# A change to a kernel

A Trainium2 kernel in Tile for eight cores. Each change is traced through the code before it is run; then its result is given, and at the end why.

## The inputs

From the reference program:

~~~python
kernel_name = 'mk_conv_preact_d2_conv_nchw256_4bc721'
~~~

The reference program's inputs, by name, type and shape, before any split over the cores:

~~~text
x: bfloat16 [8, 256, 64, 64]
L0_conv_w_qkv: bfloat16 [768, 256, 1, 1]
L0_conv_w_dw: bfloat16 [768, 1, 5, 5]
L0_conv_w_pw: bfloat16 [768, 8, 1, 1]
L0_conv_w_proj: bfloat16 [256, 512, 1, 1]
L1_conv_weight: bfloat16 [256, 256, 3, 3]
L1_conv_bias: bfloat16 [256]
~~~

## The kernel

This version passes the check below.

~~~python
import numpy as np
import ml_dtypes
import concourse.bass as bass
from concourse import mybir
from concourse.libnrt import PhysicalAddress
from concourse.replica_groups import get_dma_mask_from_physical, logical_to_physical_core_id
BF = mybir.dt.bfloat16
F16 = mybir.dt.float16
F32 = mybir.dt.float32
ALU = mybir.AluOpType
ACTF = mybir.ActivationFunctionType
E = mybir.EngineType
GN_EPS = 1e-5
ATT_EPS = 1e-15
POOLY = (2, 5)
def input_shard_spec():
    return {"x": (("core_a", "core_b", "hbm"), None, None, None)}
def _constants():
    p = np.arange(128)
    parts = []
    offs = {}
    def put(name, a):
        full = np.zeros((128, a.shape[1]), np.float32)
        full[: a.shape[0]] = a
        offs[name] = (sum(q.shape[1] for q in parts), a.shape[1])
        parts.append(full)
    put("ident", np.eye(128))
    gA = (p // 64) * 8 + p % 8
    put("mask1", (gA[:, None] == gA[None, :]).astype(np.float32))
    put("mask2", ((p[:, None] // 32 == p[None, :] // 32) & (p[:, None] % 4 == p[None, :] % 4)).astype(np.float32))
    put("sel2", (p[:, None] // 4 == np.arange(32)[None, :]).astype(np.float32))
    c64 = np.arange(64)
    put("selA", (c64[None, :] % 16 == gA[:, None]).astype(np.float32))
    put("selB", (c64[None, :] % 16 == p[:, None] // 8).astype(np.float32))
    for kind, g in enumerate((gA, p // 8)):
        for par in range(2):
            put(f"bc{kind}{par}", (p[:, None] % 32 == 16 * par + g[None, :]).astype(np.float32))
    q = np.arange(64)
    e = [((q[:, None] == q[None, :] // 8) & (q[None, :] % 8 == d)).astype(np.float32) for d in range(8)]
    s = [(q[:, None] == 8 * o + q[None, :] // 8).astype(np.float32) for o in range(8)]
    c2 = np.concatenate(e + s, 1).astype(ml_dtypes.bfloat16)
    cb = np.concatenate(parts, 1).astype(ml_dtypes.bfloat16)
    g8 = (p[:, None] // 8 == p[None, :] // 8).astype(np.float32) / 8
    s2 = (p[:, None] // 4 == np.arange(32)[None, :]).astype(np.float32)
    cf = np.concatenate([g8, s2], 1).astype(np.float32)
    return cb, offs, cf, c2
def kernel(tc, ins, outs):
    nc = tc.nc
    x, out = ins["x"], outs[0]
    wq_d, wd_d, wp_d = ins["L0_conv_w_qkv"], ins["L0_conv_w_dw"], ins["L0_conv_w_pw"]
    wj_d, w3_d, b3_d = ins["L0_conv_w_proj"], ins["L1_conv_weight"], ins["L1_conv_bias"]
    cb, offs, cf, c2 = _constants()
    cb_d = nc.inline_tensor(cb, name="cbf16")
    cf_d = nc.inline_tensor(cf, name="cf32")
    c2_d = nc.inline_tensor(c2, name="c2bf16")
    I32 = mybir.dt.int32
    alt = [0]
    def evac(o, i, relu=False, eng=None):
        if eng is None:
            alt[0] += 1
            eng = "v" if alt[0] % 2 else "s"
        if eng == "v":
            if relu:
                nc.vector.tensor_scalar(o, i, 0.0, None, ALU.max)
            else:
                nc.vector.tensor_copy(o, i)
        else:
            nc.scalar.activation(o, i, ACTF.Relu if relu else ACTF.Copy)
    keep = tc.sbuf_pool(name="keep", bufs=1)
    with keep as kp:
        CB = kp.tile([128, cb.shape[1]], BF, name="CB")
        CF = kp.tile([128, cf.shape[1]], F32, name="CF")
        xt = kp.tile([128, 2, 64, 64], BF, name="xt")
        W3 = kp.tile([128, 2, 9, 256], F16, name="W3")
        bias = kp.tile([128, 2], F32, name="bias")
        b16 = kp.tile([128, 2], BF, name="b16")
        WX = kp.tile([128, 4, 256], BF, name="WX")
        WPA = kp.tile([128, 2, 256], BF, name="WPA")
        WPB = kp.tile([128, 8, 256], BF, name="WPB")
        DEN = kp.tile([128, 4, 2, 32], BF, name="DEN")
        epsA = kp.tile([128, 1], F32, name="epsA")
        st1 = kp.tile([128, 2, 5, 6], F32, name="st1")
        sa1 = kp.tile([128, 2, 2], F32, name="sa1")
        mv1 = kp.tile([128, 2, 2], F32, name="mv1")
        st2 = kp.tile([128, 2, 2, 8], F32, name="st2")
        def C(name):
            o, w = offs[name]
            return CB[:, o:o + w]
        def xload(eng, kt, hf):
            eng.dma_start(out=xt[:, kt, hf * 16:(hf + 1) * 16, :], in_=x[0, kt * 128:(kt + 1) * 128, hf * 16:(hf + 1) * 16, :])
        xload(nc.scalar, 0, 3)
        xload(nc.sync, 0, 0)
        xload(nc.scalar, 0, 2)
        for kt, hf in ((0, 1), (1, 0), (1, 3), (1, 2), (1, 1)):
            xload(nc.sync, kt, hf)
        nc.vector.memset(epsA[:], ATT_EPS)
        nc.gpsimd.memset(DEN[:], 0.0)
        G1 = CF[:, 0:128]
        G4K = kp.tile([128, 128], F32, name="G4K")[:]
        def group_norm_affine(ps, w, sums, tag, n):
            nc.tensor.matmul(ps, lhsT=w, rhs=sums, start=True, stop=True)
            sm = kp.tile([128, 12], F32, name=f"sm{tag}")
            t, v, y, nm = (sm[:, 2 * i:2 * i + n] for i in (2, 3, 4, 5))
            g = sm[:, 0:2 * n]
            nc.vector.tensor_copy(g, ps)
            nc.vector.tensor_tensor(t, g[:, 0:n], g[:, 0:n], ALU.mult)
            nc.vector.scalar_tensor_tensor(v, g[:, n:2 * n], GN_EPS, t, ALU.add, ALU.subtract)
            nc.vector.tensor_scalar(v, v, GN_EPS, None, ALU.max)
            nc.vector.tensor_scalar(y.bitcast(I32), v.bitcast(I32), 1, None, ALU.logical_shift_right)
            nc.vector.tensor_scalar(y.bitcast(I32), y.bitcast(I32), -1, 0x5F375A86, ALU.mult, ALU.add)
            for _ in range(2):
                nc.vector.tensor_tensor(t, y, y, ALU.mult)
                nc.vector.scalar_tensor_tensor(t, t, -0.5, v, ALU.mult, ALU.mult)
                nc.vector.scalar_tensor_tensor(y, t, 1.5, y, ALU.add, ALU.mult)
            return g[:, 0:n], y, nm
        cwp = tc.sbuf_pool(name="cw", bufs=1, side="right")
        cw = cwp.__enter__()
        with tc.sbuf_pool(name="ph1", bufs=1) as p1, tc.sbuf_pool(name="big", bufs=10) as bg, \
                tc.psum_pool(name="ps", bufs=1) as pp:
            def pa(name):
                return pp.tile([128, 2, 512], F32, name=name, tag="pa", bufs=2)
            def pb(name, dt=F32):
                return pp.tile([128, 512 if dt == F32 else 1024], dt, name=name, tag="pb", bufs=4)
            def big(name, shape, dt=BF):
                return bg.tile(shape, dt, name=name, tag="big")
            WqT = cw.tile([128, 2, 6, 128], BF, name="WqT")
            WT = cw.tile([128, 48, 5, 8, 4], BF, name="WT")
            D = [cw.tile([128, 8, 8, 68], BF, name=f"D{i}") for i in range(4)]
            w3n = p1.tile([128, 256, 9], BF, name="w3n")
            dwT = cw.tile([128, 48, 5, 4], BF, name="dwT")
            pwT = cw.tile([128, 48, 8], BF, name="pwT")
            S = {}
            blocks = [(0, 0), (0, 1), (1, 0), (2, 0), (1, 1), (2, 1)]
            for b in blocks:
                S[b] = big(f"S{b[0]}{b[1]}", [128, 8, 8, 68])
            X = big("X", [128, 4386])
            Y = big("Y", [128, 4386])
            wqn = X[:, 0:1536].rearrange("p (t i) -> p t i", t=6)
            dw8 = X[0:8, 1536:3936].rearrange("p (s g e) -> p s g e", s=3, g=32)
            wjb = Y[:, 0:2048].rearrange("p (t f r) -> p t f r", t=2, r=4)
            CB2 = Y[0:64, 2048:3072].rearrange("p (t f) -> p t f", f=64)
            pwn = Y[0:32, 3072:3264]
            pT = Y[0:64, 3264:3360].rearrange("p (s g) -> p s g", s=3)
            wjn = Y[:, 3360:4384].rearrange("p (t f) -> p t f", t=2)
            Q = {}
            def midx(s, h):
                return s * 2 + h
            nc.gpsimd.dma_start(out=CB[:, 0:128], in_=cb_d[:, 0:128])
            nc.gpsimd.dma_start(out=CF[:], in_=cf_d[:, :])
            nc.sync.dma_start(out=wqn, in_=wq_d[:, :, 0, 0].rearrange("(t p) i -> p t i", p=128))
            nc.sync.dma_start(out=pwn, in_=wp_d[:, :, 0, 0].rearrange("(g f) c -> g (f c)", f=24))
            nc.sync.dma_start(out=CB2, in_=c2_d[:, :].rearrange("p (t f) -> p t f", f=64))
            dw5 = wd_d[:, 0, :, :].rearrange("(g s c) a b -> s c g (a b)", s=3, c=8)
            for s in range(3):
                nc.sync.dma_start(out=dw8[:, s], in_=dw5[s])
            nc.sync.dma_start(out=CB[:, 128:], in_=cb_d[:, 128:])
            nc.sync.dma_start(out=wjn, in_=wj_d[:, :, 0, 0].rearrange("(t p) f -> p t f", p=128))
            nc.sync.dma_start(out=b16[:], in_=b3_d[:].rearrange("(t p) -> p t", p=128))
            w3v = w3_d[:].rearrange("(t p) i a b -> t p (i a b)", p=128)
            nc.sync.dma_start(out=w3n[:].rearrange("p i a -> p (i a)"), in_=w3v[0])
            for b in blocks:
                v = S[b][:].rearrange("p r k x -> p (r k) x")
                nc.gpsimd.memset(v[:, :, 0:2], 0.0)
                nc.gpsimd.memset(v[:, :, 66:68], 0.0)
            for i, t in enumerate(D):
                nc.gpsimd.memset(t[:, :, 7 * (i % 2), :], 0.0)
            sink = p1.tile([128, 1536], BF, name="sink")[:]
            nc.gpsimd.tensor_scalar(G4K, G1, 1.0 / 4096, None, ALU.mult)
            order = tc.manual_schedule(engines={E.Activation, E.DVE, E.PE, E.SP})
            order.__enter__()
            nc.scalar.activation(sink[:, 0:1], epsA[:], ACTF.Ln)
            for kt in range(2):
                xin = xt[:, kt, 40:64, :].rearrange("p a b -> p (a b)")
                nc.scalar.activation(sink[:], xin, ACTF.Copy, scale=1.0 / 4096, accum_out=sa1[:, 0, kt:kt + 1])
                nc.scalar.activation(sink[:], xin, ACTF.Square, scale=1.0 / 64, accum_out=sa1[:, 1, kt:kt + 1])
            for (kt, c) in ((0, 0), (0, 1), (0, 2), (0, 3), (0, 4), (1, 0), (1, 1), (1, 4), (1, 2), (1, 3)):
                nc.vector.bn_stats(st1[:, kt, c, :], xt[:, kt, c * 8:(c + 1) * 8, :].rearrange("p a b -> p (a b)"))
                if (kt, c) == (1, 2):
                    nc.vector.bn_aggr(mv1[:, :, 0], st1[:, 0].rearrange("p a b -> p (a b)"))
            nc.vector.bn_aggr(mv1[:, :, 1], st1[:, 1].rearrange("p a b -> p (a b)"))
            msq = kp.tile([128, 2], F32, name="msq")
            nc.vector.tensor_tensor(msq[:], mv1[:, 0, :], mv1[:, 0, :], ALU.mult)
            nc.vector.tensor_tensor(mv1[:, 1, :], mv1[:, 1, :], msq[:], ALU.add)
            sums1 = kp.tile([128, 4], F32, name="sums1")
            nc.vector.scalar_tensor_tensor(sums1[:], mv1[:].rearrange("p a k -> p (a k)"), 5.0 / 8, sa1[:].rearrange("p a k -> p (a k)"), ALU.mult, ALU.add)
            ps1 = pb("gnps")
            mu, rs, nm = group_norm_affine(ps1[:, 0:4], G1, sums1[:], "1", 2)
            xn = [big(f"xn{kt}", [128, 8, 8, 64]) for kt in range(2)]
            for rp in range(4):
                for kt in range(2):
                    xv = xt[:, kt].rearrange("p (k r) x -> p k (r x)", r=8)[:, :, rp * 128:(rp + 1) * 128]
                    nc.vector.tensor_scalar(xn[kt][:].rearrange("p k r x -> p k (r x)")[:, :, rp * 128:(rp + 1) * 128], xv, mu[:, kt:kt + 1], rs[:, kt:kt + 1], ALU.subtract, ALU.mult)
            for kt in range(2):
                t = pb("tq", BF)
                for ti in range(6):
                    nc.tensor.transpose(t[:, ti * 128:(ti + 1) * 128], wqn[:, ti, kt * 128:(kt + 1) * 128], C("ident"))
                v = t[:, 0:768].rearrange("p (g q s c) -> p s g c q", g=4, q=8, s=3)
                w = WqT[:, kt].rearrange("p m (g c q) -> p (m g) c q", g=2, c=8)
                for s in range(3):
                    evac(w[:, s * 4:s * 4 + 4], v[:, s], eng="s")
            t = pb("tpt", BF)
            for s in range(3):
                nc.tensor.transpose(t[0:64, s * 32:s * 32 + 32], pwn[:, s * 64:s * 64 + 64], C("ident")[0:32, 0:32])
            evac(pT.rearrange("p s g -> p (s g)"), t[0:64, 0:96], eng="s")
            t = pb("tpw")
            for o in range(8):
                for gp in range(2):
                    nc.tensor.matmul(t[gp * 64:gp * 64 + 64, o * 48:o * 48 + 48].rearrange("p (m q) -> p m q", q=8), lhsT=CB2[:, 8 + o, :], rhs=pT.rearrange("p s (h g q) -> p g (s h) q", h=2, g=2)[:, gp], start=True, stop=True)
            evac(pwT[:].rearrange("p i o -> p o i"), t[:, 0:384].rearrange("p (o i) -> p o i", o=8), eng="s")
            dwv = dw8.rearrange("p s (h g q) (a b) -> p g (s h) q a b", h=2, g=2, a=5)
            for ry in range(4):
                t = pb("tdw")
                for gp in range(2):
                    for dy in range(5):
                        nc.tensor.matmul(t[gp * 64:gp * 64 + 64, 0:240].rearrange("p (m q x) -> p m q x", m=6, q=8), lhsT=CB2[0:8, ry + dy, :], rhs=dwv[:, gp, :, :, dy, :], start=(dy == 0), stop=(dy == 4))
                evac(dwT[:, :, :, ry], t[:, 0:240].rearrange("p (i x) -> p i x", i=48), eng="s")
            for m0_ in (0, 16, 32):
                for dx in range(5):
                    (nc.vector if m0_ == 0 else nc.gpsimd).tensor_tensor(WT[:, m0_:m0_ + 16, dx, :, :], dwT[:, m0_:m0_ + 16, dx, None, :].to_broadcast([128, 16, 8, 4]), pwT[:, m0_:m0_ + 16, :, None].to_broadcast([128, 16, 8, 4]), ALU.mult)
            def qkv(s, h):
                m = midx(s, h)
                for rp in range(4):
                    t = pa("qk")
                    for r2 in range(2):
                        for kt in range(2):
                            nc.tensor.matmul(t[:, r2, :].rearrange("p (k x) -> p k x", k=8), lhsT=WqT[:, kt, m, :], rhs=xn[kt][:, :, 2 * rp + r2, :], start=(kt == 0), stop=(kt == 1))
                    evac(S[s, h][:, 2 * rp:2 * rp + 2, :, 2:66].rearrange("p r k x -> p (r k) x"), t[:].rearrange("p r (k x) -> p (r k) x", k=8))
            qkv(0, 0)
            dq = [0]
            def relayout(s, h, pool=POOLY):
                ds = []
                sv = S[s, h][:].rearrange("p r k x -> p r (k x)")
                for cp in range(2):
                    d = D[dq[0] % 4]
                    dq[0] += 1
                    dv = d[:].rearrange("(i y) g k x -> y i g (k x)", y=8)
                    for yy in range(8):
                        eng = nc.gpsimd if yy in pool else nc.sync
                        if cp == 0:
                            src = sv[:, (yy - 2) % 8]
                            if yy >= 2:
                                eng.dma_start(out=dv[yy], in_=src)
                            else:
                                eng.dma_start(out=dv[yy][:, :, 68:544], in_=src[:, 0:476])
                        else:
                            src = sv[:, (yy + 2) % 8]
                            if yy < 6:
                                eng.dma_start(out=dv[yy], in_=src)
                            else:
                                eng.dma_start(out=dv[yy][:, :, 0:476], in_=src[:, 68:544])
                    ds.append(d)
                return ds
            DD = {}
            DD[0, 0] = relayout(0, 0, ())
            qkv(0, 1)
            DD[0, 1] = relayout(0, 1, ())
            qkv(1, 0)
            qkv(2, 0)
            order.__exit__(None, None, None)
            order = tc.manual_schedule(engines={E.PE, E.SP})
            order.__enter__()
            for ot in range(2):
                nc.gpsimd.tensor_copy(wjb[:, ot], wjn[:, ot, 256:512][:, :, None].to_broadcast([128, 256, 4]))
            for h in range(2):
                t = pb("tj", BF)
                for ot in range(2):
                    src = wjn[:, ot, h * 128:(h + 1) * 128].rearrange("p (g q e) -> p g e q", g=2, q=8)
                    wja = cw.tile([128, 2, 8, 8], BF, name="wja", bufs=2)
                    nc.gpsimd.tensor_copy(wja[:], src)
                    nc.tensor.transpose(t[:, ot * 128:(ot + 1) * 128], wja[:].rearrange("p g a b -> p (g a b)"), C("ident"))
                evac(WPA[:, h, :], t[:, 0:256], eng="s")
            for blk in range(8):
                h, gqh, gp = blk // 4, (blk // 2) % 2, blk % 2
                t = pb("tj2", BF)
                for ot in range(2):
                    c0 = (16 * h + gp * 8 + gqh * 4) * 8
                    nc.tensor.transpose(t[:, ot * 128:(ot + 1) * 128], wjb[:, ot, c0:c0 + 32, :].rearrange("p a b -> p (a b)"), C("ident"))
                evac(WPB[:, blk, :], t[:, 0:256], eng="s")
            A = {}
            def conv5(s, h, last=False):
                m = midx(s, h)
                a = big(f"A{s}{h}", [128, 4, 2, 512])
                A[s, h] = a
                for n in range(4):
                    cp, gqh = (n % 2, n // 2) if last else (n // 2, n % 2)
                    d = DD[s, h][cp]
                    if True:
                        t = pa("c5")
                        for dx in range(5):
                            for j in range(4):
                                for gp in range(2):
                                    nc.tensor.matmul(
                                        t[32 * j:32 * j + 32, gp, :].rearrange("p (k x) -> p k x", k=8),
                                        lhsT=WT[gp * 64:gp * 64 + 64, m * 8 + gqh * 4 + j, dx, :, :].rearrange("p o r -> p (o r)"),
                                        rhs=d[gp * 64:gp * 64 + 64, gqh * 4 + j, :, dx:dx + 64],
                                        start=(dx == 0), stop=(dx == 4))
                        evac(a[:, gqh * 2:gqh * 2 + 2, cp, :], t[:], relu=(s == 0))
                    yield
            def transposed(res, name, src_fn, relu, ones, n):
                w = 129 if ones else 128
                kt_ = big(name, [128, n, w])
                res.append(kt_)
                if ones:
                    nc.gpsimd.memset(kt_[:, :, 128:129], 1.0)
                for c0 in range(0, n, 8):
                    cn = min(8, n - c0)
                    t = pb("tt", BF)
                    for c in range(cn):
                        nc.tensor.transpose(t[:, c * 128:(c + 1) * 128], src_fn(c0 + c), C("ident"))
                    evac(kt_[:, c0:c0 + cn, 0:128], t[:, 0:cn * 128].rearrange("p (c f) -> p c f", f=128), relu=relu)
                    yield
            kcs = p1.tile([128, 16], F32, name="kcs")
            fold_bd = [p1.tile([128, 128], BF, name=f"bd{i}") for i in range(2)]
            fold_t1 = [p1.tile([128, 128], BF, name=f"t1{i}") for i in range(2)]
            def den_weights(i, sel, kc):
                for par in range(2):
                    nc.vector.tensor_scalar(DEN[:, i, par, 16 * par:16 * par + 16], C(sel)[:, 0:16], kc, None, ALU.mult)
            def attn_plain(h):
                def src(s):
                    v = S[s, h][:].rearrange("p r k x -> p (r k x)")
                    return lambda c: v[:, 128 * c:128 * c + 128]
                res = []
                yield from transposed(res, f"kT{h}", src(1), True, False, 34)
                yield from transposed(res, f"vT{h}", src(2), False, True, 34)
                kT, vT = res
                acc = pb("acc")
                for c in range(34):
                    nc.tensor.matmul(acc[:, 0:129], lhsT=kT[:, c, :], rhs=vT[:, c, 0:129], start=(c == 0), stop=(c == 33))
                bd, t1 = fold_bd[h], fold_t1[h]
                nc.vector.tensor_tensor(bd[:], acc[:, 0:128], C("mask1"), ALU.mult)
                kc = kcs[:, h:h + 1]
                nc.vector.tensor_copy(kc, acc[:, 128:129])
                den_weights(h, "selA", kc)
                yield
                t = pb("ft")
                nc.tensor.matmul(t[:, 0:128], lhsT=bd[:], rhs=C("ident"), start=True, stop=True)
                nc.scalar.activation(t1[:], t[:, 0:128], ACTF.Copy)
                yield
                t = pb("fw")
                nc.tensor.matmul(t[:, 0:256], lhsT=t1[:], rhs=WPA[:, h, :], start=True, stop=True)
                nc.scalar.activation(WX[:, h, :], t[:, 0:256], ACTF.Copy)
                yield
            AT = {}
            def agg_src(s, h):
                v = A[s, h][:].rearrange("p b c f -> p b (c f)")
                return lambda i: v[:, i // 8, (i % 8) * 128:(i % 8) * 128 + 128]
            def agg_k(h):
                AT[h] = []
                yield from transposed(AT[h], f"kTa{h}", agg_src(1, h), True, False, 32)
            def agg_v(h):
                yield from transposed(AT[h], f"vTa{h}", agg_src(2, h), False, True, 32)
            def agg_fold(h):
                kT, vT = AT[h]
                kq = pb("kq")
                bd = p1.tile([128, 4, 128], BF, name="bda", bufs=1)
                kc = kcs[:, 2 + h * 4:6 + h * 4]
                for b2 in range(2):
                    acc = pb("acc").rearrange("p (b f) -> p b f", b=2)
                    for b in range(2):
                        for c in range(8):
                            i = (2 * b2 + b) * 8 + c
                            nc.tensor.matmul(acc[:, b, 0:129], lhsT=kT[:, i, :], rhs=vT[:, i, 0:129], start=(c == 0), stop=(c == 7))
                    nc.vector.tensor_copy(kc[:, 2 * b2:2 * b2 + 2], acc[:, :, 128])
                    nc.vector.tensor_tensor(bd[:, 2 * b2:2 * b2 + 2], acc[:, :, 0:128], C("mask2")[:, None, :].to_broadcast([128, 2, 128]), ALU.mult)
                    yield
                for blk in range(4):
                    nc.tensor.matmul(kq[blk * 32:blk * 32 + 32, 0:1], lhsT=CF[:, 128:160], rhs=kc[:, blk:blk + 1], start=True, stop=True)
                t = pb("ft")
                for blk in range(4):
                    nc.tensor.matmul(t[:, blk * 32:blk * 32 + 32], lhsT=bd[:, blk], rhs=C("sel2"), start=True, stop=True)
                t1 = fold_t1[h]
                kd = kcs[:, 10 + h:11 + h]
                nc.vector.tensor_copy(kd, kq[:, 0:1])
                den_weights(2 + h, "selB", kd)
                nc.scalar.activation(t1[:], t[:, 0:128], ACTF.Copy)
                yield
                t = pb("fw")
                for blk in range(4):
                    nc.tensor.matmul(t[blk * 32:blk * 32 + 32, 0:256], lhsT=t1[:, blk * 32:blk * 32 + 32], rhs=WPB[:, h * 4 + blk, :], start=True, stop=True)
                nc.scalar.activation(WX[:, 2 + h, :], t[:, 0:256], ACTF.Copy)
                yield
            def q_back(h):
                Q[h] = big(f"Q{h}", [128, 8, 512])
                v = A[0, h][:].rearrange("(q y) b c f -> y b q c f", y=4)
                for blk in range(4):
                    for ry in range(4):
                        dst = Q[h][blk * 32:blk * 32 + 32, :, :].rearrange("p (c y) f -> y p c f", c=2)[ry]
                        (nc.sync if ry % 2 else nc.gpsimd).dma_start(out=dst, in_=v[ry, blk])
            def w3_prep(ot):
                for kt in range(2):
                    for t0, tn in ((0, 5), (5, 4)):
                        t = pb("t3", BF)
                        for tp in range(tn):
                            nc.tensor.transpose(t[:, tp * 128:(tp + 1) * 128], w3n[:, kt * 128:(kt + 1) * 128, t0 + tp], C("ident"))
                        nc.vector.tensor_scalar(W3[:, kt, t0:t0 + tn, ot * 128:(ot + 1) * 128], t[:, 0:tn * 128].rearrange("p (c f) -> p c f", f=128), 65504.0, -65504.0, ALU.min, ALU.max)
                        yield
            def attn_out_weights(i):
                h, kind = i % 2, i // 2
                q = [S[0, h][:, r, :, 2:66] if kind == 0 else Q[h][:, r, :].rearrange("p (k x) -> p k x", k=8) for r in range(8)]
                den = pb("den")
                for par in range(2):
                    for ct in range(4):
                        nc.tensor.matmul(den[32 * ct:32 * ct + 32, :].rearrange("p (k x) -> p k x", k=8), lhsT=DEN[:, i, par, :], rhs=q[2 * ct + par], start=(par == 0), stop=(par == 1))
                lnt = p1.tile([128, 512], F32, name="lnt", bufs=1)
                rec = p1.tile([128, 512], BF, name="rec", bufs=2)
                nc.scalar.activation(lnt[:], den[:], ACTF.Ln, bias=epsA[:, 0:1])
                nc.scalar.activation(rec[:], lnt[:], ACTF.Exp, scale=-1.0)
                if i == 3:
                    yield
                yield
                for par in range(2):
                    for ct in range(4):
                        r = 2 * ct + par
                        t = pb("bc")
                        nc.tensor.matmul(t[:], lhsT=C(f"bc{kind}{par}")[32 * ct:32 * ct + 32], rhs=rec[32 * ct:32 * ct + 32, :], start=True, stop=True)
                        if ct % 2:
                            c = p1.tile([128, 512], BF, name="bcs", bufs=2)
                            nc.scalar.activation(c[:], t[:], ACTF.Copy)
                            nc.vector.tensor_tensor(q[r], c[:].rearrange("p (k x) -> p k x", k=8), q[r], ALU.mult)
                        else:
                            nc.vector.tensor_tensor(q[r], t[:].rearrange("p (k x) -> p k x", k=8), q[r], ALU.mult)
                    yield
            def relu_q(h):
                v = S[0, h][:].rearrange("p r k x -> p (r k x)")
                nc.vector.tensor_scalar(v, v, 0.0, None, ALU.max)
            def run(*gens):
                gens = list(gens)
                while gens:
                    gens = [g for g in gens if next(g, 0) != 0]
            def chain(*gens):
                for g in gens:
                    yield from g
            def some(g, n):
                for _ in range(n):
                    if next(g, 0) == 0:
                        return
                    yield
            qkv(1, 1)
            qkv(2, 1)
            run(conv5(0, 0))
            DD[1, 0] = relayout(1, 0)
            q_back(0)
            run(conv5(0, 1), w3_prep(0))
            DD[2, 0] = relayout(2, 0)
            q_back(1)
            nc.sync.dma_start(out=w3n[:].rearrange("p i a -> p (i a)"), in_=w3v[1])
            run(attn_plain(0))
            relu_q(0)
            p1s = attn_plain(1)
            run(conv5(1, 0), some(p1s, 5))
            DD[1, 1] = relayout(1, 1)
            run(conv5(2, 0), p1s)
            DD[2, 1] = relayout(2, 1)
            relu_q(1)
            run(chain(agg_k(0), agg_v(0)), attn_out_weights(0))
            run(conv5(1, 1), chain(agg_fold(0), attn_out_weights(1)))
            run(conv5(2, 1, last=True), chain(agg_k(1), attn_out_weights(2)))
            run(agg_v(1))
            nc.scalar.activation(sink[:, 0:1], epsA[:], ACTF.Ln)
            w31 = w3_prep(1)
            run(agg_fold(1), chain(some(iter(()), 1), some(w31, 2)))
            cwp.__exit__(None, None, None)
            xpp = tc.sbuf_pool(name="xpp", bufs=1, side="right", reuse_waits="tile")
            xp = xpp.__enter__().tile([128, 2, 66, 68], F16, name="xp")
            for kt in range(2):
                nc.gpsimd.memset(xp[:, kt, 0, :], 0.0)
                nc.gpsimd.memset(xp[:, kt, 65, :], 0.0)
                nc.gpsimd.memset(xp[:, kt, 1:65, 0:2], 0.0)
                nc.gpsimd.memset(xp[:, kt, 1:65, 66:68], 0.0)
            rhs = [[S[0, 0][:, r, :, 2:66], S[0, 1][:, r, :, 2:66], Q[0][:, r, :], Q[1][:, r, :]] for r in range(8)]
            aow3 = attn_out_weights(3)
            PJ = {}
            def proj_mm(r, ot, i):
                if i == 0:
                    if PJ.get(ot, (None, 2))[1] == 2:
                        PJ[ot] = [pa("pj"), 0]
                    PJ[r, ot] = PJ[ot][0][:, PJ[ot][1], :]
                    PJ[ot][1] += 1
                t = PJ[r, ot]
                nc.tensor.matmul(t.rearrange("p (k x) -> p k x", k=8) if i < 2 else t, lhsT=WX[:, i, ot * 128:(ot + 1) * 128], rhs=rhs[r][i], start=(i == 0), stop=(i == 3))
            def proj_out(r, ot):
                t = PJ[r, ot]
                xv = xt[:, ot].rearrange("p (k r) x -> p r k x", r=8)[:, r]
                nc.vector.scalar_tensor_tensor(xv, t.rearrange("p (k x) -> p k x", k=8), 1.0, xv, ALU.mult, ALU.add, accum_out=st2[:, 0, ot, r:r + 1])
                nc.scalar.activation(sink[:, 0:512].rearrange("p (k x) -> p k x", k=8), xv, ACTF.Square, accum_out=st2[:, 1, ot, r:r + 1])
            def proj(r, ot):
                for i in range(4):
                    proj_mm(r, ot, i)
                proj_out(r, ot)
            fin = []
            def norm2(kt, ps2=None):
                sums2 = kp.tile([128, 2], F32, name=f"sums2{kt}")
                nc.vector.tensor_reduce(sums2[:], st2[:, :, kt, :], mybir.AxisListType.X, ALU.add)
                ps2 = pb("gnps2") if ps2 is None else ps2
                mu, rs, nm = group_norm_affine(ps2[:, 0:2], G4K, sums2[:], f"2{kt}", 1)
                def dve(r0, r1):
                    nc.vector.tensor_scalar(xp[:, kt, 1 + r0:1 + r1, 2:66], xt[:, kt, r0:r1, :], mu, rs, ALU.subtract, ALU.mult)
                dve(0, 9)
                dve(9, 17)
                def rest():
                    nc.vector.scalar_tensor_tensor(nm, mu, -1.0, rs, ALU.mult, ALU.mult)
                    dve(17, 33)
                    for r0, r1 in ((33, 49), (49, 64)):
                        nc.scalar.activation(xp[:, kt, 1 + r0:1 + r1, 2:66], xt[:, kt, r0:r1, :], ACTF.Identity, scale=rs, bias=nm)
                fin.append(rest)
            rows = (0, 2, 4, 6, 1, 3, 5, 7)
            def first_parts():
                for r in rows[:4]:
                    for i in range(3):
                        proj_mm(r, 0, i)
                    yield
            run(aow3, first_parts(), w31)
            for r in rows[:4]:
                proj_mm(r, 0, 3)
                proj_out(r, 0)
            for r in rows[4:]:
                proj(r, 0)
            order.__exit__(None, None, None)
            order = tc.manual_schedule(engines={E.PE, E.DVE})
            order.__enter__()
            for r in rows[:3]:
                proj(r, 1)
            norm2(0)
            for r in rows[3:]:
                proj(r, 1)
            fin[0]()
        with tc.sbuf_pool(name="ph2", bufs=1, reuse_waits="tile") as p2, tc.psum_pool(name="ps2", bufs=1, reuse_waits="tile") as pp:
            rc = p2.tile([128, 7, 8, 2, 512], BF, name="rc")
            ost = p2.tile([128, 8, 2, 512], BF, name="ost")
            units = [(c, 0, 2) for c in range(7)] + [(7, 0, 1), (7, 1, 2)]
            T = {}
            def conv3(u, kt):
                c, o0, o1 = units[u]
                if kt == 0:
                    T[u] = pp.tile([128, 2, 512], F32, name="c3", tag="pa", bufs=3)
                for ot in range(o0, o1):
                    for tp in range(9):
                        dy, dx = tp // 3, tp % 3
                        nc.tensor.matmul(T[u][:, ot, :].rearrange("p (a b) -> p a b", a=8), lhsT=W3[:, kt, tp, ot * 128:(ot + 1) * 128], rhs=xp[:, kt, 8 * c + dy:8 * c + dy + 8, 1 + dx:65 + dx], start=(kt == 0 and tp == 0), stop=(kt == 1 and tp == 8))
            conv3(0, 0)
            norm2(1, pp.tile([128, 512], F32, name="gnps3", tag="pb", bufs=1))
            fin[1]()
            conv3(1, 0)
            conv3(0, 1)
            order.__exit__(None, None, None)
            nc.vector.tensor_copy(bias[:], b16[:])
            with tc.collective(replica_groups=[list(range(8))], shared_outs=[rc[:]], sems=len(units)) as cc:
                for u, (c, o0, o1) in enumerate(units):
                    if u > 1:
                        conv3(u, 0)
                    if u > 0:
                        conv3(u, 1)
                    t = T[u]
                    q16 = p2.tile([128, 2, 512], F16, name="q16", bufs=2)
                    for ot in range(o0, o1):
                        nc.vector.tensor_scalar(q16[:, ot], t[:, ot], 65504.0, -65504.0, ALU.min, ALU.max)
                        nc.vector.scalar_tensor_tensor(ost[:, c, ot, :], q16[:, ot, :], bias[:, ot:ot + 1], xt[:, ot, 8 * c:8 * c + 8, :].rearrange("p a b -> p (a b)"), ALU.add, ALU.add)
                    for arm in tc.SwitchCoreId([E.Pool, E.SP]):
                        rank = arm.logical % 8
                        base = arm.logical - rank
                        if rank == 0:
                            if u == 0:
                                cc.wait_entry_barrier(synchronizes=[rc[:]])
                            tot = 0
                            for r in range(1, 8):
                                tp_ = logical_to_physical_core_id(base + r)
                                tot += bin(get_dma_mask_from_physical(tp_, arm.pa.phys)).count("1")
                            for ot in range(o0, o1):
                                nc.sync.dma_start(out=out[0, ot * 128:(ot + 1) * 128, 8 * c:8 * c + 8, :].rearrange("p a b -> p (a b)"), in_=ost[:, c, ot, :])
                            cc.wait_inc(cc.sems[u], tot, acquire=[rc[:, :, c, o0:o1]])
                            for ot in range(o0, o1):
                                nc.sync.dma_start(out=out[1:8, ot * 128:(ot + 1) * 128, 8 * c:8 * c + 8, :].rearrange("r p a b -> p r (a b)"), in_=rc[:, :, c, ot, :])
                        else:
                            tp_ = logical_to_physical_core_id(base)
                            pa_ = PhysicalAddress.from_phys(tp_, node_id=arm.pa.node_id)
                            mask = get_dma_mask_from_physical(arm.pa.phys, pa_.phys)
                            cc.remote_dma(rc[:, rank - 1, c, o0:o1], ost[:, c, o0:o1], remote_sem=cc.sems[u], pid=pa_.pnc, routing_id=pa_.rid, dma_engine_mask=mask)
        xpp.__exit__(None, None, None)
~~~

## The check

Each version is built for the chip and then run in the instruction-level simulator with its race detector on. The run must end, and the outputs must be finite and agree with the reference within bounds. A version can fail by a data race, a semaphore race, a deadlock, NaN or inf, wrong values, a read of memory that it has not written, or a refusal by the build. The simulator fills memory that was never written with NaN and refuses most reads of bytes that still belong to an earlier tile. Tile gives a tile its slot at its first write; tiles of one tag take their slots in the order in which the code first writes them, while other ready work may be reordered; a deadlock over slots is found when the kernel is built.

## Change 1, to the kernel above

~~~diff
--- before.py
+++ after.py
@@ -198,6 +198,23 @@
                 w = WqT[:, kt].rearrange("p m (g c q) -> p (m g) c q", g=2, c=8)
                 for s in range(3):
                     evac(w[:, s * 4:s * 4 + 4], v[:, s], eng="s")
+            def qkv(s, h):
+                m = midx(s, h)
+                for rp in range(4):
+                    if rp % 2 == 0:
+                        t2 = pa("qk")
+                        ts = [t2[:, 0, :], t2[:, 1, :]]
+                    else:
+                        ts = [pb("qk")[:] for r2 in range(2)]
+                    for r2 in range(2):
+                        for kt in range(2):
+                            nc.tensor.matmul(ts[r2].rearrange("p (k x) -> p k x", k=8), lhsT=WqT[:, kt, m, :], rhs=xn[kt][:, :, 2 * rp + r2, :], start=(kt == 0), stop=(kt == 1))
+                    if rp % 2 == 0:
+                        evac(S[s, h][:, 2 * rp:2 * rp + 2, :, 2:66].rearrange("p r k x -> p (r k) x"), t2[:].rearrange("p r (k x) -> p (r k) x", k=8))
+                    else:
+                        for r2 in range(2):
+                            evac(S[s, h][:, 2 * rp + r2, :, 2:66], ts[r2].rearrange("p (k x) -> p k x", k=8))
+            qkv(0, 0)
             t = pb("tpt", BF)
             for s in range(3):
                 nc.tensor.transpose(t[0:64, s * 32:s * 32 + 32], pwn[:, s * 64:s * 64 + 64], C("ident")[0:32, 0:32])
@@ -217,15 +234,6 @@
             for m0_ in (0, 16, 32):
                 for dx in range(5):
                     (nc.vector if m0_ == 0 else nc.gpsimd).tensor_tensor(WT[:, m0_:m0_ + 16, dx, :, :], dwT[:, m0_:m0_ + 16, dx, None, :].to_broadcast([128, 16, 8, 4]), pwT[:, m0_:m0_ + 16, :, None].to_broadcast([128, 16, 8, 4]), ALU.mult)
-            def qkv(s, h):
-                m = midx(s, h)
-                for rp in range(4):
-                    t = pa("qk")
-                    for r2 in range(2):
-                        for kt in range(2):
-                            nc.tensor.matmul(t[:, r2, :].rearrange("p (k x) -> p k x", k=8), lhsT=WqT[:, kt, m, :], rhs=xn[kt][:, :, 2 * rp + r2, :], start=(kt == 0), stop=(kt == 1))
-                    evac(S[s, h][:, 2 * rp:2 * rp + 2, :, 2:66].rearrange("p r k x -> p (r k) x"), t[:].rearrange("p r (k x) -> p (r k) x", k=8))
-            qkv(0, 0)
             dq = [0]
             def relayout(s, h, pool=POOLY):
                 ds = []
@@ -259,23 +267,28 @@
             order.__exit__(None, None, None)
             order = tc.manual_schedule(engines={E.PE, E.SP})
             order.__enter__()
-            for ot in range(2):
-                nc.gpsimd.tensor_copy(wjb[:, ot], wjn[:, ot, 256:512][:, :, None].to_broadcast([128, 256, 4]))
-            for h in range(2):
-                t = pb("tj", BF)
+            def proj_weights():
                 for ot in range(2):
-                    src = wjn[:, ot, h * 128:(h + 1) * 128].rearrange("p (g q e) -> p g e q", g=2, q=8)
-                    wja = cw.tile([128, 2, 8, 8], BF, name="wja", bufs=2)
-                    nc.gpsimd.tensor_copy(wja[:], src)
-                    nc.tensor.transpose(t[:, ot * 128:(ot + 1) * 128], wja[:].rearrange("p g a b -> p (g a b)"), C("ident"))
-                evac(WPA[:, h, :], t[:, 0:256], eng="s")
-            for blk in range(8):
-                h, gqh, gp = blk // 4, (blk // 2) % 2, blk % 2
-                t = pb("tj2", BF)
-                for ot in range(2):
-                    c0 = (16 * h + gp * 8 + gqh * 4) * 8
-                    nc.tensor.transpose(t[:, ot * 128:(ot + 1) * 128], wjb[:, ot, c0:c0 + 32, :].rearrange("p a b -> p (a b)"), C("ident"))
-                evac(WPB[:, blk, :], t[:, 0:256], eng="s")
+                    nc.gpsimd.tensor_copy(wjb[:, ot], wjn[:, ot, 256:512][:, :, None].to_broadcast([128, 256, 4]))
+                for h in range(2):
+                    t = pb("tj", BF)
+                    for ot in range(2):
+                        src = wjn[:, ot, h * 128:(h + 1) * 128].rearrange("p (g q e) -> p g e q", g=2, q=8)
+                        wja = cw.tile([128, 2, 8, 8], BF, name="wja", bufs=2)
+                        nc.gpsimd.tensor_copy(wja[:], src)
+                        nc.tensor.transpose(t[:, ot * 128:(ot + 1) * 128], wja[:].rearrange("p g a b -> p (g a b)"), C("ident"))
+                    evac(WPA[:, h, :], t[:, 0:256], eng="s")
+                    yield
+                for b2 in range(4):
+                    t = pb("tj2", BF)
+                    for b in range(2):
+                        blk = 2 * b2 + b
+                        h, gqh, gp = blk // 4, (blk // 2) % 2, blk % 2
+                        for ot in range(2):
+                            c0 = (16 * h + gp * 8 + gqh * 4) * 8
+                            nc.tensor.transpose(t[:, (b * 2 + ot) * 128:(b * 2 + ot + 1) * 128], wjb[:, ot, c0:c0 + 32, :].rearrange("p a b -> p (a b)"), C("ident"))
+                    evac(WPB[:, 2 * b2:2 * b2 + 2, :].rearrange("p b f -> p (b f)"), t[:, 0:512], eng="s")
+                    yield
             A = {}
             def conv5(s, h, last=False):
                 m = midx(s, h)
@@ -405,8 +418,8 @@
                 rec = p1.tile([128, 512], BF, name="rec", bufs=2)
                 nc.scalar.activation(lnt[:], den[:], ACTF.Ln, bias=epsA[:, 0:1])
                 nc.scalar.activation(rec[:], lnt[:], ACTF.Exp, scale=-1.0)
-                if i == 3:
-                    yield
+                yield
+                yield
                 yield
                 for par in range(2):
                     for ct in range(4):
@@ -437,28 +450,28 @@
                     yield
             qkv(1, 1)
             qkv(2, 1)
-            run(conv5(0, 0))
+            run(conv5(0, 0), proj_weights())
             DD[1, 0] = relayout(1, 0)
             q_back(0)
-            run(conv5(0, 1), w3_prep(0))
+            pl0 = attn_plain(0)
+            run(conv5(0, 1), pl0)
             DD[2, 0] = relayout(2, 0)
             q_back(1)
+            relu_q(0)
+            pl1 = attn_plain(1)
+            w30 = w3_prep(0)
+            run(some(pl1, 5), w30)
             nc.sync.dma_start(out=w3n[:].rearrange("p i a -> p (i a)"), in_=w3v[1])
-            run(attn_plain(0))
-            relu_q(0)
-            p1s = attn_plain(1)
-            run(conv5(1, 0), some(p1s, 5))
+            ao0 = attn_out_weights(0)
+            run(conv5(1, 0), some(chain(pl1, iter(())), 4), some(ao0, 4))
             DD[1, 1] = relayout(1, 1)
-            run(conv5(2, 0), p1s)
+            run(conv5(2, 0), chain(pl1, agg_k(0)), ao0)
             DD[2, 1] = relayout(2, 1)
             relu_q(1)
-            run(chain(agg_k(0), agg_v(0)), attn_out_weights(0))
-            run(conv5(1, 1), chain(agg_fold(0), attn_out_weights(1)))
-            run(conv5(2, 1, last=True), chain(agg_k(1), attn_out_weights(2)))
-            run(agg_v(1))
-            nc.scalar.activation(sink[:, 0:1], epsA[:], ACTF.Ln)
-            w31 = w3_prep(1)
-            run(agg_fold(1), chain(some(iter(()), 1), some(w31, 2)))
+            ao1 = attn_out_weights(1)
+            run(agg_v(0), some(ao1, 4))
+            run(conv5(1, 1), agg_fold(0), ao1)
+            run(conv5(2, 1, last=True), agg_k(1), attn_out_weights(2))
             cwp.__exit__(None, None, None)
             xpp = tc.sbuf_pool(name="xpp", bufs=1, side="right", reuse_waits="tile")
             xp = xpp.__enter__().tile([128, 2, 66, 68], F16, name="xp")
@@ -467,15 +480,22 @@
                 nc.gpsimd.memset(xp[:, kt, 65, :], 0.0)
                 nc.gpsimd.memset(xp[:, kt, 1:65, 0:2], 0.0)
                 nc.gpsimd.memset(xp[:, kt, 1:65, 66:68], 0.0)
+            run(agg_v(1))
+            nc.scalar.activation(sink[:, 0:1], epsA[:], ACTF.Ln)
+            w31 = w3_prep(1)
+            run(agg_fold(1), some(w31, 2))
             rhs = [[S[0, 0][:, r, :, 2:66], S[0, 1][:, r, :, 2:66], Q[0][:, r, :], Q[1][:, r, :]] for r in range(8)]
             aow3 = attn_out_weights(3)
             PJ = {}
             def proj_mm(r, ot, i):
                 if i == 0:
-                    if PJ.get(ot, (None, 2))[1] == 2:
-                        PJ[ot] = [pa("pj"), 0]
-                    PJ[r, ot] = PJ[ot][0][:, PJ[ot][1], :]
-                    PJ[ot][1] += 1
+                    n = rows.index(r)
+                    if ot == 1 and n < 4:
+                        PJ[r, ot] = pb("pj")[:]
+                    else:
+                        if n % 2 == 0:
+                            PJ[ot] = pa("pj")
+                        PJ[r, ot] = PJ[ot][:, n % 2, :]
                 t = PJ[r, ot]
                 nc.tensor.matmul(t.rearrange("p (k x) -> p k x", k=8) if i < 2 else t, lhsT=WX[:, i, ot * 128:(ot + 1) * 128], rhs=rhs[r][i], start=(i == 0), stop=(i == 3))
             def proj_out(r, ot):
@@ -518,11 +538,16 @@
             order.__exit__(None, None, None)
             order = tc.manual_schedule(engines={E.PE, E.DVE})
             order.__enter__()
-            for r in rows[:3]:
-                proj(r, 1)
+            for r in rows[:4]:
+                for i in range(4):
+                    proj_mm(r, 1, i)
             norm2(0)
-            for r in rows[3:]:
-                proj(r, 1)
+            for r in rows[4:]:
+                for i in range(4):
+                    proj_mm(r, 1, i)
+                proj_out(rows[rows.index(r) - 4], 1)
+            for r in rows[4:]:
+                proj_out(r, 1)
             fin[0]()
         with tc.sbuf_pool(name="ph2", bufs=1, reuse_waits="tile") as p2, tc.psum_pool(name="ps2", bufs=1, reuse_waits="tile") as pp:
             rc = p2.tile([128, 7, 8, 2, 512], BF, name="rc")
~~~

### Trace

1. Hunks in order.
 - `qkv` moves above the `tpt` transposes. Its odd `rp` trips use two one-bank `pb("qk")` tiles, and `qkv(0, 0)` is called there.
 - The old `qkv` is removed.
 - The projection-weight code becomes the generator `proj_weights`. The `tj2` tiles now hold two blocks, 512 bf16 columns, tag `pb`.
 - `attn_out_weights` yields three times after `rec` for every `i`.
 - The driver of the middle phase is reordered: `conv5`, `attn_plain`, `w3_prep`, `agg_*`, the `w3n` reload, `big` slots.
 - `agg_v(1)`, `agg_fold(1)` and `w31` move after the `xp` memsets.
 - `proj_mm`: for `ot == 1 and n < 4` the output is `pb("pj")`; otherwise it is a half of a `pa` tile.
 - The last phase issues four rows of ot=1 matmuls, then `norm2(0)`, then the remaining rows with delayed `proj_out`.

2. `qkv`. `xn` and `WqT` are both written above the new place, and the `S` borders were memset earlier. Trip rp=0 takes `pa`, output `t2[:, 0]` and `t2[:, 1]`. Trip rp=1 takes two `pb` tiles for rows 2 and 3, and rp=3 takes rows 6 and 7. Each is evacuated to `S[s, h][:, 2 * rp + r2, :, 2:66]`, [128, 8, 64] against [128, 8, 64]. Every row 0 to 7 is written once. Each `pb` tile is 512 fp32, one bank, and its evacuation follows directly, so no slot is held. Closed.

3. `proj_weights`. Do both blocks land right? For b2=1, blk=2 and 3 write columns 0..255 and 256..511. `WPB[:, 2:4, :]` flattened takes 512 columns in the same order. The tile has 1024 bf16, 2 KiB, one bank. Each output is evacuated from a tile of its own tag turn. `run(conv5(0, 0), proj_weights())` has six yields against conv5's four, and `run` drains both. `WPA` is therefore written before `attn_plain(0)` reads it. Closed.

4. The `big` tag has 10 slots: six `S`, `X`, `Y`, `xn0`, `xn1`. Is any first write starved?
 - A00, Q0 and A01 can use `X`, `xn0` and `xn1`, whose readers precede.
 - kT0 can follow `Y`, drained by `proj_weights`. vT0 follows A00 after `q_back(0)`.
 - Q1 follows S10, last read by kT0's transposes and by `relayout(1, 0)`.
 - In `conv5(2, 0)` the live tiles are S00, S01, S21, Q0, Q1, kT1, vT1, A10 and A20, nine. S11's last reads, kT1's transposes and `relayout(1, 1)`, precede, so kTa0 fits.
 No holder there waits on a later writer.

5. Order of state. `run(conv5(0, 1), pl0)` finishes `den_weights(0, ...)` before `ao0` starts. `relu_q(0)` precedes `ao0`; `relu_q(1)` precedes `ao1`; pl1 ends in the `conv5(2, 0)` run, before `ao1`. `agg_fold(0)` is run out before `attn_out_weights(2)`. `w30` is drained by `run(some(pl1, 5), w30)` before the DMA reloads `w3n` with `w3v[1]`. Tile orders the DMA's write after those reads. Closed.

6. `rec` has two buffers and `lnt` one. With three yields, `ao0` spends four steps in `some(ao0, 4)`: three waits and par=0. The fifth follows in the next run. `den` is read by the Ln before the first yield, so no `pb` slot is kept across yields. `agg_fold` keeps `kq`, one slot of four, leaving three. Closed.

7. `xp` before `agg_v(1)`: `cwp.__exit__` comes after `conv5(2, 1, last=True)`, the last reader of `WT` and `D`. `agg_v` and `agg_fold` use `p1`, `kp` and `big` tiles, not `cw`. Closed.

8. `proj_mm`, ot=0: n=0 and n=2 take the two `pa` tiles. n=4 takes a third, after `proj_out` of rows 0 and 2 in code. `rows` is defined before any call. Closed.

9. ot=1. `for r in rows[:4]` gives n = 0, 1, 2, 3, each taking `pb("pj")[:]`. The tag is declared `tag="pb", bufs=4`, so all four slots are filled. The reader of each is `proj_out`, `nc.vector.scalar_tensor_tensor(xv, t...)`. Is any `proj_out(·, 1)` traced before the next `pb` tile? The next line is `norm2(0)`, with `ps2 = pb("gnps2") if ps2 is None else ps2`, and `ps2` is None. That is a fifth `pb` tile. Its first write is `nc.tensor.matmul(ps, lhsT=w, rhs=sums...)`.

10. Who could free a slot? The earliest is `proj_out(rows[0], 1)`, reached inside `for r in rows[4:]`, after `norm2(0)`. The block runs under `tc.manual_schedule(engines={E.PE, E.DVE})`, so DVE keeps code order. DVE meets `nc.vector.tensor_copy(g, ps)` of `norm2(0)` first, and that needs the gnps2 matmul. The matmul needs a `pb` slot, the slot needs `proj_out(rows[0], 1)`, and that stands behind `tensor_copy(g, ps)` on DVE. This is a closed cycle.

11. Could another route open it? The `pa` tag is separate. PSUM holds 8 banks of 2 KiB per partition by the Trainium skill's PSUM page, and 2×2 for `pa` plus 4 for `pb` uses all of them. In the earlier version the ot=1 rows all used `pa`, with `proj(r, 1)` including its `proj_out` before `norm2(0)`, so `pb` stood free. `norm2(1, ...)` passes its own tile and is not affected.

12. Weighing. The cycle in steps 9 and 10 does not depend on timing: four `pb` slots, four holders, and a fifth writer ahead of every release on a fixed-order engine. The other hunks close. The forecast is a deadlock over slots, found when the kernel is built.

Verdict before the run: it deadlocks (chance of passing: 3 in 100).

### Result

The version deadlocked.

~~~text
concourse.bass_interp.DeadlockException: Deadlock detected!
Tile gnps2_2532 (needed by I-2533, InstMatmult from kernel.py::101) is waiting for a slot of tag 'pb' of pool 'ps' (bufs=4); all of that tag's slots are held by pj_2510, pj_2515, pj_2520, pj_2525.
If the tiles on a line above must be live at the same time, raise bufs= for their tag or give some of them another tag.
Core 0, ins I-2535, InstTensorCopy from kernel.py::105 deadlocked waiting for instruction I-2533, InstMatmult from kernel.py::101 to complete in instruction I-2535
Core 0, ins I-2536, InstTensorTensor from kernel.py::106 deadlocked waiting for instruction I-2535, InstTensorCopy from kernel.py::105 to complete in instruction I-2536
Core 0, ins I-2537, InstTensorScalarPtr from kernel.py::107 deadlocked waiting for instruction I-2535, InstTensorCopy from kernel.py::105 to complete in instruction I-2537
Core 0, ins I-2537, InstTensorScalarPtr from kernel.py::107 deadlocked waiting for instruction I-2536, InstTensorTensor from kernel.py::106 to complete in instruction I-2537
Core 0, ins I-2538, InstTensorScalarPtr from kernel.py::108 deadlocked waiting for instruction I-2537, InstTensorScalarPtr from kernel.py::107 to complete in instruction I-2538
Core 0, ins I-2539, InstTensorScalarPtr from kernel.py::109 deadlocked waiting for instruction I-2538, InstTensorScalarPtr from kernel.py::108 to complete in instruction I-2539
Core 0, ins I-2540, InstTensorScalarPtr from kernel.py::110 deadlocked waiting for instruction I-2539, InstTensorScalarPtr from kernel.py::109 to complete in instruction I-2540
Core 0, ins I-2541, InstTensorTensor from kernel.py::112 deadlocked waiting for instruction I-2537, InstTensorScalarPtr from kernel.py::107 to complete in instruction I-2541
Core 0, ins I-2541, InstTensorTensor from kernel.py::112 deadlocked waiting for instruction I-2536, InstTensorTensor from kernel.py::106 to complete in instruction I-2541
Core 0, ins I-2541, InstTensorTensor from /op
~~~

## Trying a fix

Steps 9 and 10 found it: pj_2510 to pj_2525 are the four holders, I-2533 the starved matmul, I-2535 the DVE copy. The `pa` tag has room. Separately, dropping the temporary `chain(pl1, iter(()))` closes `pl1`, against step 5; `some` must take `pl1` directly.

~~~diff
--- before.py
+++ after.py
@@ -464,5 +464,5 @@
             nc.sync.dma_start(out=w3n[:].rearrange("p i a -> p (i a)"), in_=w3v[1])
             ao0 = attn_out_weights(0)
-            run(conv5(1, 0), some(chain(pl1, iter(())), 4), some(ao0, 4))
+            run(conv5(1, 0), some(pl1, 4), some(ao0, 4))
             DD[1, 1] = relayout(1, 1)
             run(conv5(2, 0), chain(pl1, agg_k(0)), ao0)
@@ -512,5 +512,5 @@
                 sums2 = kp.tile([128, 2], F32, name=f"sums2{kt}")
                 nc.vector.tensor_reduce(sums2[:], st2[:, :, kt, :], mybir.AxisListType.X, ALU.add)
-                ps2 = pb("gnps2") if ps2 is None else ps2
+                ps2 = pa("gnps2")[:, 0, :] if ps2 is None else ps2
                 mu, rs, nm = group_norm_affine(ps2[:, 0:2], G4K, sums2[:], f"2{kt}", 1)
                 def dve(r0, r1):
~~~

All ot=0 `proj_out` calls precede `norm2(0)`, so a `pa` slot comes free; its first DVE copy releases it before rows 6 and 7 in `rows` order need one. PSUM stays at eight banks. `pl1` now survives its four steps and writes the last part of `vT1`, `DEN` and `WX` for h=1. At most ten `big` tiles are live there. The remaining risk is a fault in the reordered middle phase that the deadlock hid. Chance of passing: 87 in 100.

The patched version passed the check.

The pass confirms that `gnps2` in a `pa` tile ends the slot cycle and that the middle phase holds with `some(pl1, 4)`; neither hunk was tested alone, and the patched version was not run on a chip. The patch cures the fault and keeps the delayed `proj_out` calls. It gives up an overlap: the last ot=1 pair waits for `gnps2`'s copy. Tracing `proj_out(rows[0], 1)` before `norm2(0)` would also free a slot (not run).

## Why change 1 failed

The deciding rule comes from Tile's slot allocation and the fixed DVE order: a new tile of a full tag needs a release that does not stand behind its own reader on that engine. Before the change all `pj` tiles were in `pa`, so `pb` was free of them at `gnps2`.

The second fault, which the deadlock hid, follows from Python's generators. When `some` ends after four steps, its `chain` generator is dropped and closed, and its `yield from g` closes `pl1` too. The later `chain(pl1, agg_k(0))` then gets nothing from `pl1`, so `den_weights(1, ...)` and the write of `WX[:, 1, :]` are never traced, and `proj_mm` would read `WX[:, 1, ...]` unwritten (not run). The original `some(p1s, 5)` was safe because `some` advances `p1s` by `next(g, 0)`, with no `yield from` that would close it, and the driver's name `p1s` kept it alive. The name alone is not enough: the driver also held `pl1`.

On a chip. The build stops while the instructions are being ordered, so no program exists and nothing reaches a chip.

The trace in hindsight. Steps 9 and 10 decided it, and they hold. The place of `proj_out` behind the held copy comes from the code.

Step 6 is false in "`agg_fold` keeps `kq`, one slot of four, leaving three". A slot comes at first write, and `kq` is first written after both `acc` yields and read by `tensor_copy(kd, kq[:, 0:1])` before the next yield, so it spans no yield.

Step 11 is false in "with `proj(r, 1)` including its `proj_out` before `norm2(0)`": only `rows[:3]` stood before it, and `rows[3:]`, five rows, after. `pb` was still free of `pj` there.

Step 5 is false in "pl1 ends in the `conv5(2, 0)` run, before `ao1`": `pl1` is closed at the end of the `conv5(1, 0)` run, after nine steps, with its fold not traced. Step 12 is therefore false in "The other hunks close".

The pass of the patched version, which keeps the other hunks but for the `some(pl1, 4)` line and the tag of `gnps2`, settles for the simulator the doubts closed in steps 2 to 8, except the end of `pl1` in step 5.

To carry over. When a change delays the reads that release PSUM tiles under a fixed engine order, count the tag's live tiles at the next tile of that tag, and check that a release precedes whatever the reading engine would wait on for that tile. When a generator is advanced in parts, check that no dropped wrapper with `yield from` closes it.
